# A change to a kernel

A Trainium2 kernel in raw Bass. Each change is traced through the code before it is run; then its result is given, and at the end why.

## The inputs

From the reference program:

~~~python
kernel_name = 'mk_conv_seq_d2_conv_nchw128_r4_8f1e76'
~~~

The reference program's inputs, by name, type and shape:

~~~text
x: float32 [8, 32, 32, 32]
L0_conv_ln1_g: float32 [32]
L0_conv_ln1_b: float32 [32]
L0_conv_scale: float32 [1]
L0_conv_q1: float32 [32, 32, 1, 1]
L0_conv_q3: float32 [32, 32, 3, 3]
L0_conv_k1: float32 [32, 32, 1, 1]
L0_conv_k3: float32 [32, 32, 3, 3]
L0_conv_v1: float32 [32, 32, 1, 1]
L0_conv_v3: float32 [32, 32, 3, 3]
L0_conv_o_w: float32 [32, 32, 1, 1]
L0_conv_ln2_g: float32 [32]
L0_conv_ln2_b: float32 [32]
L0_conv_g1: float32 [64, 32, 1, 1]
L0_conv_g3: float32 [64, 64, 3, 3]
L0_conv_i1: float32 [64, 32, 1, 1]
L0_conv_i3: float32 [64, 64, 3, 3]
L0_conv_r1: float32 [32, 64, 1, 1]
L1_conv_conv1_w: float32 [32, 32, 3, 3]
L1_conv_conv1_b: float32 [32]
L1_conv_conv2_w: float32 [32, 32, 3, 3]
L1_conv_conv2_b: float32 [32]
L1_conv_mask_w: float32 [32, 32, 3, 3]
L1_conv_mask_b: float32 [32]
L1_conv_q_w: float32 [32, 32, 1, 1]
L1_conv_q_b: float32 [32]
L1_conv_k_w: float32 [32, 32, 1, 1]
L1_conv_k_b: float32 [32]
L1_conv_v_w: float32 [32, 32, 1, 1]
L1_conv_v_b: float32 [32]
~~~

## The kernel

This version passes the check below. Parts that the changes do not touch are left out, as marked.

~~~python
from contextlib import ExitStack
import concourse.bass as bass
from concourse import mybir
F32 = mybir.dt.float32
BF16 = mybir.dt.bfloat16
ALU = mybir.AluOpType
ACT = mybir.ActivationFunctionType
AX = mybir.AxisListType
P = 128
B, C, H, W = 8, 32, 32, 32
PAIRS = B // 2
R = P // C
RH = H // R
BLK = RH * W
PW = W + 2
PLANE = (H + 2) * W
D = 4
EC = 64
EPS = 1e-5
# ... lines 20 to 22 left out
KH, KW = TH + 2, TW + 2
KEYS = KH * KW
TA, TB = RH // TH, W // TW
# ... lines 26 to 32 stand in the diff
V_END = V_OW + D * C
WD = W // D
SLOTS = D + 3
I_MEAN, I_SHIFT, I_MOMENT, I_WAIT, I_BLOCK_VAR, I_VAR, I_RSTD = range(7)
# ... lines 37 to 39 left out
        self.sem, self.counts, self.start = sem, counts, start
    def at(self, pair, k):
        assert k or self.start, self.sem
        return sum(self.counts[:pair]) + k + self.start
    def before(self, pair):
        return self.at(pair, 0)
    def done(self, pair):
        return self.at(pair, self.counts[pair])
def build(nc, x, shape_consts, vectors, w1_qkv, w3_qkv, w1_gi, w3_gi, conv_w, l1_qkv, r1_t, out):
    with ExitStack() as ctx:
        def sb(name, shape, dt=F32):
            return ctx.enter_context(nc.sbuf_tensor(name, shape, dt))
        def sem(name):
            return ctx.enter_context(nc.semaphore(name))
        signals = []
        def signal(name, per_pair, start=0):
            signals.append(Signal(sem(name), per_pair, start))
            return signals[-1]
        ps = ctx.enter_context(nc.psum_tensor("ps", [P, 8, BANK], F32))
        kc = sb("kc", [P, K_END])
        vec = sb("vec", [P, V_END])
        w1a = sb("w1a", [C, 3 * C])
# ... lines 62 to 68 stand in the diff
        w_bd = sb("w_bd", [P, 3, P])
        w_r1 = sb("w_r1", [P, 2, C])
        ident_bf = sb("ident_bf", [P, P], BF16)
# ... lines 72 to 75 left out
        neg_half = sb("neg_half", [P, 2 * RH])
        x_norm = sb("x_norm", [P, 2, BLK])
        x_res = sb("x_res", [P, 2, BLK])
        x1 = sb("x1", [P, 2, BLK])
        x2 = sb("x2", [P, 2, BLK])
        out_s = sb("out_s", [P, 2, BLK])
        ln1_out = sb("ln1_out", [P, SLOTS, 2, RH * WD])
# ... lines 83 to 93 stand in the diff
        v4 = sb("v4", [P, 2, BLK])
        sc_m = sb("sc_m", [P, 2 * D, C])
        sc_d = sb("sc_d", [P, 2 * D])
        sm = sb("sm", [P, 4, 2 * D])
        mix_p = sb("mix_p", [P, 2, D, C])
# ... lines 99 to 106 left out
        inorm_v = sb("inorm_v", [P, 7, 2])
# ... lines 108 to 117 left out
        p_t = sb("p_t", [P, UNITS // 2 * R, 2, TH * TW])
        out1 = sb("out1", [P, 2 * BLK])
        res = sb("res", [P, 2 * BLK])
        pv = sb("pv", [P, 2 * BLK])
        dif = sb("dif", [P, 2 * BLK])
# ... lines 123 to 135 stand in the diff
        copies[2] = {"dve": [(3, r) for r in range(R)], "act": [(2, r) for r in range(R)],
# ... lines 137 to 147 stand in the diff
        g_qkt_sb = signal("qkt_in_sbuf", 2)
        g_v4 = signal("v4_in_psum", 1, start=1)
        g_v4_sb = signal("v4_in_sbuf", 1)
# ... lines 151 to 155 left out
        g_x1 = signal("x1_done", 1)
        g_i = signal("gate_info_in_psum", 4, start=1)
# ... lines 158 to 194 left out
        x_dram, out_dram = [t.rearrange("n p m -> p n m") for t in (x, out)]
        def is_first(pair):
            return pair == 0
# ... lines 198 to 207 left out
        def plane(t):
            return t[:, :, :].rearrange("p i (y x) -> p i y x", x=W)
        def shift_copies(copy, src, planes, s, row_blocks):
            cut_left, cut_right = max(1 - s, 0), max(s - 1, 0)
            n = W - cut_left - cut_right
            for r in row_blocks:
                ins = copy(plane(planes)[C * s:C * s + C, :, 1 + RH * r:1 + RH * r + RH, cut_left:cut_left + n],
# ... lines 215 to 225 stand in the diff
            return ins
        def slots_free(engine, pair):
            if pair > 1:
                engine.wait_ge(g_v4.sem, g_v4.done(pair - 2))
        Z_LN1 = 4
        Z_PADS = Z_LN1 + 7
        W_QKV, W_ALL = 3, 8
        @block.sync
        def _(sp):
# ... lines 235 to 246 stand in the diff
                sp.dma_start(w_r1[EC * h:EC * h + EC, h, :], r1_t).then_inc(s_diag, 16)
            for g in signals:
                if g.start:
                    sp.sem_inc(g.sem, g.start)
            def ln1_planes(pair):
                slots_free(sp, pair)
                sp.wait_ge(g_ln[0].sem, g_ln[0].done(pair))
                for s, r in copies[pair]["dma"]:
                    sp.dma_start(slot_planes(pair, s, r), slots_of(s, r)).then_inc(planes_by["ln1"]["dma"].sem, 16)
            def halo(pair):
                sp.wait_ge(g_xm.sem, g_xm.done(pair))
                sp.dma_start(xm[C:P, :, 0, :], xm[0:P - C, :, RH, :]).then_inc(g_halo.sem, 16)
                sp.dma_start(xm[0:P - C, :, RH + 1, :], xm[C:P, :, 1, :]).then_inc(g_halo.sem, 16)
            def store(pair):
# ... lines 261 to 268 stand in the diff
                    sp.wait_ge(g_x1.sem, g_x1.done(pair - 1))
                load(x_res, g_x, pair)
            def step(pair, norm):
# ... lines 272 to 274 left out
                halo(pair)
                if norm:
                    ln1_planes(pair + 3)
# ... lines 278 to 284 stand in the diff
            load_res(1)
            ln1_planes(2)
            step(0, True)
            step(PAIRS - 3, False)
            but_last, last = PAIRS - 2, PAIRS - 1
# ... lines 290 to 293 left out
            sp.wait_ge(g_out.sem, g_out.done(last))
        @block.gpsimd
        def _(pool):
            nc.gpsimd.memset(neg_half[:, :], -0.5).then_inc(s_zero, 1)
# ... lines 298 to 303 stand in the diff
                nc.gpsimd.tensor_tensor(ln_s[n][:, 3, :], ln_s[n][:, 2, :], neg_half[:, :], ALU.pow)\
                  .then_inc(rs.sem, 1)
            def inorm_rstd(pair):
                pool.wait_ge(g_in.sem, g_in.at(pair, 7))
                nc.gpsimd.tensor_tensor(inorm_v[:, I_RSTD, :], inorm_v[:, I_VAR, :], neg_half[:, 0:2], ALU.pow)\
                  .then_inc(g_inr.sem, 1)
            def scaled_weights(pair):
# ... lines 311 to 317 stand in the diff
            def residual(pair):
                g = g_res
                pool.wait_ge(g_xm.sem, g_xm.at(pair, 1))
                pool.wait_ge(g_fin.sem, g_fin.before(pair))
                nc.gpsimd.tensor_tensor(omm[:, :], ones[:, :], msk[:, :], ALU.subtract).then_inc(g.sem, 1)
                pool.wait_ge(g_o1.sem, g_o1.done(pair))
                pool.wait_ge(g_x2.sem, g_x2.done(pair))
                nc.gpsimd.tensor_tensor(res[:, :], out1[:, :], flat(x2[:, :, :]), ALU.add).then_inc(g.sem, 1)
                pool.wait_ge(g.sem, g.at(pair, 1))
                nc.gpsimd.tensor_tensor(dif[:, :], omm[:, :], out1[:, :], ALU.mult).then_inc(g.sem, 1)
                pool.wait_ge(g.sem, g.at(pair, 3))
                nc.gpsimd.tensor_tensor(res[:, :], res[:, :], dif[:, :], ALU.subtract).then_inc(g.sem, 1)
            def final(pair):
                g = g_fin
                pool.wait_ge(g_pv_sb.sem, g_pv_sb.done(pair))
                nc.gpsimd.tensor_tensor(dif[:, :], pv[:, :], omm[:, :], ALU.mult).then_inc(g.sem, 1)
                pool.wait_ge(g.sem, g.at(pair, 1))
                pool.wait_ge(g_out.sem, g_out.before(pair))
                nc.gpsimd.tensor_tensor(flat(out_s[:, :, :]), dif[:, :], res[:, :], ALU.add).then_inc(g.sem, 1)
            def step(pair, norm):
                residual(pair)
                if norm:
                    rstd(0, pair + 3)
                rstd(1, pair + 2)
                inorm_rstd(pair + 1)
                scaled_weights(pair + 1)
                final(pair)
            def clear_rows(t, width):
# ... lines 346 to 353 stand in the diff
            clear_edges(sh_x2)
            clear_edges(sh_in)
            clear(xm)
# ... lines 357 to 363 stand in the diff
            rstd(0, 2)
            pool.wait_ge(s_diag, 16 * (1 + R + 2))
            rstd(1, 1)
# ... lines 367 to 369 left out
            step(PAIRS - 3, False)
            but_last, last = PAIRS - 2, PAIRS - 1
            residual(but_last)
            inorm_rstd(last)
            scaled_weights(last)
            final(but_last)
# ... lines 376 to 388 stand in the diff
                act.wait_ge(src_ready.sem, src_ready.done(pair))
                if name == "ln1":
                    slots_free(act, pair)
                    slot_copies(act_copy, pair, "act").then_inc(planes_by[name]["act"].sem, 1)
                else:
                    act.wait_ge(reader.sem, reader.before(pair))
                    shift_copies(act_copy, src, dst, 1, (R - 1,))
                    shift_copies(act_copy, src, dst, 2, range(R)).then_inc(planes_by[name]["act"].sem, 1)
            def qk_t_evac(pair, i):
                act.wait_ge(g_qkt.sem, g_qkt.at(pair, i + 1))
                act.wait_ge(g_gram.sem, g_gram.before(pair))
                nc.scalar.activation(qk_t[:, i, :], ps[:, i, :], ACT.Copy).then_inc(g_qkt_sb.sem, 1)
            def v4_evac(pair):
                act.wait_ge(g_v4.sem, g_v4.done(pair))
                act.wait_ge(g_y.sem, g_y.before(pair))
                nc.scalar.activation(v4[:, :, :].rearrange("p i m -> p (i m)"), ps[:, 2, :], ACT.Copy)\
                  .then_inc(g_v4_sb.sem, 1)
            def load_exp_table():
                nc.scalar.activation(table_in[:, :], vec[:, V_SCALE:V_SCALE + 1], ACT.Exp)
            def head_exp(pair):
                act.wait_ge(g_score.sem, g_score.at(pair, 5))
                nc.scalar.activation(sm[:, 2, :], sm[:, 1, :], ACT.Exp).then_inc(g_pexp.sem, 1)
            def gelu(pair, n):
                act.wait_ge(g_i.sem, g_i.at(pair, n + 1))
                act.wait_ge(g_gi.sem, g_gi.before(pair))
                nc.scalar.activation(gate[EC:P, n, :], ps[0:EC, GI_BANKS[n], :], ACT.Gelu).then_inc(g_gelu.sem, 1)
            def conv1_evac(pair, early=False):
                act.wait_ge(g_in.sem, g_in.at(pair, 1))
                act.wait_ge(g_act.sem, g_act.before(pair))
                nc.scalar.activation(hc[:, :, :].rearrange("p i m -> p (i m)"), ps[:, conv1_bank(early), :],
                                     ACT.Identity, bias=vec[:, V_BC1:V_BC1 + 1]).then_inc(g_c1_sb.sem, 1)
# ... lines 420 to 431 left out
            def q_evac(pair):
                act.wait_ge(g_q.sem, g_q.done(pair))
                act.wait_ge(g_s.sem, g_s.before(pair))
                for r in range(R // 2):
                    rows = slice(C * r, C * r + C)
# ... lines 437 to 460 left out
            def probs_t(pair):
                act.wait_ge(g_pv.sem, g_pv.before(pair))
                for t in range(2):
                    act.wait_ge(g_t.sem, g_t.at(pair, t + 1))
                    for h in range(2):
                        rows = slice(KSLOT * h, KSLOT * h + KSLOT)
# ... lines 467 to 474 left out
            def ln1_planes(pair):
                planes("ln1", ln1_out, sh_ln1, g_ln[0], g_v4, pair)
# ... lines 477 to 482 left out
            def step(pair, norm):
# ... lines 484 to 502 left out
                if norm:
                    ln1_planes(pair + 3)
                gelu(pair + 1, 2)
                gelu(pair + 1, 3)
                probs_t(pair)
                x2_planes(pair + 1)
# ... lines 509 to 539 stand in the diff
            load_exp_table()
            squares(1, last)
            conv1_evac(but_last)
# ... lines 543 to 562 left out
            key_windows(last)
            window_exp(last)
            out1_evac(last, True)
# ... lines 566 to 577 stand in the diff
                for d in range(2):
                    nc.vector.tensor_copy(w_qk[:, :, d, :, :].rearrange("p y m o -> p m y o"), qk_f[:, d])\
                      .then_inc(s_wready, 1)
                nc.vector.tensor_copy(w_v[:, :, :], ps[:, 2, 0:3 * C].rearrange("p (y o) -> p y o", o=C))\
                  .then_inc(s_wready, 1)
            def other_constants():
                dve.wait_ge(s_fold, 2)
                gi_f = ps[0:3 * C, 1, 0:6 * EC].rearrange("p (m y o) -> p m y o", m=2, o=EC)
                nc.vector.tensor_copy(w_gi[:, :, :, :].rearrange("p y m o -> p m y o"), gi_f).then_inc(s_wready, 1)
                nc.vector.reciprocal(inv_scale[:, :], vec[:, V_SCALE:V_SCALE + 1]).then_inc(s_wready, 1)
                nc.vector.tensor_scalar(half_bm[:, :], vec[:, V_BM:V_BM + 1], 0.5, None, ALU.mult)\
                  .then_inc(s_wready, 1)
                dve.wait_ge(s_consts, 16)
                nc.vector.tensor_copy(ident_bf[:, :], kc[:, K_ID:K_ID + P]).then_inc(s_wready, 1)
                nc.vector.tensor_copy(win_bf[:, :], kc[:, K_WIN:K_END]).then_inc(s_wready, 1)
                dve.wait_ge(s_wready, W_ALL)
            def clear(*buffers):
                for t in buffers:
                    nc.vector.memset(t[:], 0.0).then_inc(s_late, 1)
            def ln_per_row(n, k):
# ... lines 598 to 603 stand in the diff
                nc.vector.reduce_sum(ln_s[n][:, 0, :], x3, AX.X).then_inc(g.sem, 1)
                dve.wait_ge(g.sem, g.at(pair, 1))
                nc.vector.scalar_tensor_tensor(out=ln_c[n][:, :, :], in0=ln_per_row(n, 0), scalar=1.0 / W, in1=x3,
                                               op0=ALU.mult, op1=ALU.subtract).then_inc(g.sem, 1)
# ... lines 608 to 610 left out
            def ln_var(n, pair):
                g, sq = g_ln[n], g_sq[n]
                dve.wait_ge(sq.sem, sq.done(pair))
                nc.vector.reduce_sum(ln_s[n][:, 1, :], ln_q[n][:, :, :], AX.X).then_inc(g.sem, 1)
                dve.wait_ge(g.sem, g.at(pair, 4))
                nc.vector.tensor_scalar(ln_s[n][:, 2, :], ln_s[n][:, 1, :], 1.0 / W, EPS, ALU.mult, ALU.add)\
                  .then_inc(g.sem, 1)
            def ln_apply(n, dst, name, pair):
                g, rs = g_ln[n], g_rs[n]
                dve.wait_ge(rs.sem, rs.done(pair))
# ... lines 621 to 624 left out
                by_col, centered = ln_per_col(2 * n + 1), ln_d[n][:, :, :]
                if n == 0:
                    to = dst[:, 1:1 + D, :, :].rearrange("p d i (y x) -> p d (i y) x", x=WD)
                    by_col, centered = [t.rearrange("p y (x d) -> p d y x", d=D) for t in (by_col, centered)]
                else:
                    to = dst[:, :, :].rearrange("p i (y x) -> p (i y) x", x=W)
                nc.vector.tensor_tensor(to, by_col, centered, ALU.subtract).then_inc(g.sem, 1)
            def ln1_neighbours(pair):
                g = g_ln[0]
                dve.wait_ge(g.sem, g.at(pair, 7))
                rows = ln1_out[:, :, :, :].rearrange("p d i (y x) -> p d (i y) x", x=WD)
                nc.vector.tensor_copy(rows[:, 0, :, 1:WD], rows[:, D, :, 0:WD - 1]).then_inc(g.sem, 1)
# ... lines 637 to 651 left out
            def ln1_center(pair):
                dve.wait_ge(g_xn.sem, g_xn.done(pair))
                ln_center(0, x_norm[:, :, :], pair)
            def ln1_apply(pair):
                ln_apply(0, ln1_out, "ln1", pair)
                ln1_neighbours(pair)
                planes("ln1", ln1_out, sh_ln1, g_ln[0], g_v4, pair)
# ... lines 659 to 708 left out
            def ln2_apply(pair):
                ln_apply(1, ln2_out, "ln2", pair)
                planes("ln2", ln2_out, sh_ln2, g_ln[1], g_i, pair)
# ... lines 712 to 828 left out
            def final(pair):
# ... lines 830 to 833 left out
                nc.vector.scalar_tensor_tensor(out=dif[:, :], in0=ps[:, 5, :], scalar=vec[:, V_BV:V_BV + 1],
                                               in1=omm[:, :], op0=ALU.add, op1=ALU.mult).then_inc(g.sem, 1)
                dve.wait_ge(g.sem, g.at(pair, 1))
                dve.wait_ge(g_out.sem, g_out.before(pair))
                nc.vector.tensor_tensor(flat(out_s[:, :, :]), dif[:, :], res[:, :], ALU.add).then_inc(g.sem, 1)
# ... lines 839 to 841 left out
            def step(pair, norm):
# ... lines 843 to 864 left out
                if norm:
                    ln1_apply(pair + 3)
                gated(pair + 1, 0)
                gated(pair + 1, 1)
# ... lines 869 to 900 stand in the diff
            x2_all(0)
            step(0, True)
            step(PAIRS - 3, False)
            but_last, last = PAIRS - 2, PAIRS - 1
# ... lines 905 to 933 left out
            window_softmax(last)
            window_probs(last)
            v_evac(last)
# ... lines 937 to 944 stand in the diff
                        at, q = 3 * C * (2 * d + m), C * (s + d)
                        nc.tensor.matmul(ps[q:q + C, 0, at:at + 3 * C], w1a[:, C * m:C * m + C],
                                         w3a[:, s, m, :], start=True, stop=True)
            for s in range(3):
# ... lines 949 to 954 stand in the diff
                                          w1b[:, C * m:C * m + C], w3b[:, s, m, :], start=True, stop=True)
            mm.then_inc(s_fold, 1)
            def stay_busy(n, bank, at=0):
                for _ in range(n):
                    nc.tensor.matmul(ps[:, bank, at:BANK], busy[:, 0:P], busy[:, 0:BANK - at],
                                     start=True, stop=True)
            def block_conv(planes, bank, weight):
                for dy in range(3):
                    for r in range(R):
                        mm = nc.tensor.matmul(ps[C * r:C * r + C, bank, :], weight(dy),
                                              plane(planes)[:, :, RH * r + dy:RH * r + dy + RH, 0:W],
                                              start=(dy == 0), stop=(dy == 2))
                return mm
# ... lines 968 to 975 stand in the diff
                    for d in range(0, D, 2):
                        to = ps[:, i, 2 * P * h:2 * P * h + 2 * P]\
                            .rearrange("p (m d c) -> p d m c", m=2, d=D)[:, d:d + 2, :, :]
                        for dy in range(3):
                            y = H // 2 * h + dy
                            mm = nc.tensor.matmul(to, sh_ln1[pair % 2][:, d, i, WD * y:WD * y + P],
                                                  w_qk[:, dy, :, :, :].rearrange("p d m c -> p (d m c)"),
# ... lines 983 to 995 stand in the diff
                for i in range(2):
                    pe.wait_ge(g_qkt_sb.sem, g_qkt_sb.at(pair, i + 1))
                    t = qk_t[:, i, :].rearrange("p (h m k) -> p h m k", h=2, m=2)
                    for h in range(2):
                        mm = nc.tensor.matmul(ps[:, 3, P * i:P * i + P], t[:, h, 1, :], t[:, h, 0, :],
                                              start=(h == 0), stop=(h == 1))
                mm.then_inc(g_gram.sem, 1)
            def by_head(pair):
                pe.wait_ge(g_score.sem, g_score.at(pair, 2))
                nc.tensor.matmul(ps[:, 3, 2 * P:2 * P + 2 * D], kc[:, K_HEAD:K_HEAD + P], sc_d[:, :],
                                 start=True, stop=True).then_inc(g_rep.sem, 1)
            def attn_out(pair):
                pe.wait_ge(g_score.sem, g_score.done(pair))
                pe.wait_ge(g_v4_sb.sem, g_v4_sb.done(pair))
                for i in range(2):
                    mm = nc.tensor.matmul(ps[:, 3, BLK * i:BLK * i + BLK],
                                          mix[:, i, :, :].rearrange("p j o -> p (j o)"), v4[:, i, :],
                                          start=True, stop=True)
                mm.then_inc(g_y.sem, 1)
            def front_read(pair):
# ... lines 1016 to 1032 stand in the diff
                    mm = nc.tensor.matmul(ps[C * r:C * r + C, 1, :], w_r1[:, r // 2, :],
                                          gi[:, :, BLK * (r % 2):BLK * (r % 2) + BLK], start=True, stop=True)
                mm.then_inc(g_r1.sem, 1)
            def conv1(pair, early=False, busy_for=0):
# ... lines 1037 to 1040 left out
                block_conv(sh_x2, conv1_bank(early), lambda dy: w_conv[:, 0, dy, :]).then_inc(g_c1.sem, 1)
# ... lines 1042 to 1052 left out
            def refine_conv(k, bank):
                for i in range(2):
                    for dy in range(3):
                        for r in range(R):
                            mm = nc.tensor.matmul(ps[C * r:C * r + C, bank, BLK * i:BLK * i + BLK],
# ... lines 1058 to 1068 left out
            def window_q(pair):
                pe.wait_ge(g_xm.sem, g_xm.done(pair))
                for ia in range(2 * TA):
# ... lines 1072 to 1074 left out
                    mm = nc.tensor.matmul(ps[:, 4, P * ia:P * ia + P], w_bd[:, 0, :], rhs, start=True, stop=True)
                mm.then_inc(g_q.sem, 1)
            def window_k(pair, busy_for=0):
# ... lines 1078 to 1082 left out
                for i in range(2):
                    mm = nc.tensor.matmul(ps[:, 5 + i, 0:(RH + 2) * PW], w_bd[:, 1, :],
# ... lines 1085 to 1097 left out
            def window_scores(pair, busy_for=0):
# ... lines 1099 to 1101 left out
                for bank in range(2):
                    nc.tensor.matmul(ps[:, 5 + bank, 0:UPB * KEYS], ident_bf[:, :], win_bf[:, :],
                                     start=True, stop=False, skip_group_check=True)
                    for n in range(UPB):
                        u = UPB * bank + n
                        i, a, b = u // (TA * TB), u // TB % TA, u % TB
                        for r in range(0, R, 2):
                            mm = nc.tensor.matmul(ps[C * r:C * r + 2 * C, 5 + bank, KEYS * n:KEYS * n + KEYS],
# ... lines 1110 to 1112 left out
                    mm.then_inc(g_s.sem, 1)
            def probs_transposed(pair):
                for t in range(UNITS // 2):
# ... lines 1116 to 1118 left out
                    mm = nc.tensor.transpose(ps[:, (7, 4)[t // 4], P * (t % 4):P * (t % 4) + P],
                                             prob[:, 2 * t:2 * t + 2, :].rearrange("p u k -> p (u k)"),
                                             kc[:, K_ID:K_ID + P])
                    if t % 4 == 3:
                        mm.then_inc(g_t.sem, 1)
            def window_out(pair, busy_for=0):
                stay_busy(busy_for, 5)
                pe.wait_ge(g_t_sb.sem, g_t_sb.done(pair))
                for t in range(UNITS // 2):
                    i, a, b = t // (TA * TB // 2), t // (TB // 2) % TA, 2 * (t % (TB // 2))
                    for r in range(R):
                        o = ps[C * r:C * r + C, 5, :].rearrange("p (i a y b x) -> p i a b y x", i=2, a=TA, b=TB, x=TW)
                        mm = nc.tensor.matmul(o[:, i, a, b:b + 2, :, :], v_t[:, t, C * r:C * r + C],
                                              p_t[:, R * t + r, :, :].rearrange("p h m -> p (h m)"),
                                              start=True, stop=True)
                mm.then_inc(g_pv.sem, 1)
            def step(pair, norm):
# ... lines 1136 to 1145 left out
                by_head(pair + 2)
                conv2(pair)
                front_read(pair + 2)
                stay_busy(2 if norm else 5, 5)
                window_q(pair)
# ... lines 1151 to 1158 stand in the diff
                reduce_1(pair + 1)
# ... lines 1160 to 1192 stand in the diff
            attn_out(last)
            conv1(but_last, busy_for=2)
            stay_busy(6, 0)
            average_mean(but_last)
            stay_busy(1, 0)
# ... lines 1198 to 1207 stand in the diff
            window_scores(but_last)
            conv1(last, True)
            window_v(but_last)
            average_mean(last, True)
            stay_busy(1, 1)
# ... lines 1213 to 1260 left out
        "w3_qkv": np.stack([taps(L0[k]) for k in ("q3", "k3", "v3")], axis=2)
                    .transpose(1, 0, 2, 3, 4).reshape(C, 3, 3, 3 * C),
        "w1_gi": np.concatenate([L0[k].reshape(EC, C) for k in ("g1", "i1")], axis=1),
        "w3_gi": np.stack([taps(L0[k]) for k in ("g3", "i3")], axis=2)
                   .transpose(1, 0, 2, 3, 4).reshape(EC, 3, 2, 3 * EC),
        "conv_w": np.stack([taps(L1[k]).reshape(3 * C, 3, C) for k in ("conv1_w", "conv2_w", "mask_w")], axis=1),
# ... lines 1267 to 1279 left out
~~~

## The check

Each version is built for the chip and then run in the instruction-level simulator with its race detector on. The run must end, and the outputs must be finite and agree with the reference within bounds. A version can fail by a data race, a semaphore race, a deadlock, NaN or inf, wrong values, a read of memory that it has not written, or a refusal by the build. The simulator fills memory that was never written with NaN and refuses most reads of bytes that still belong to an earlier tile. The race detector takes semaphore waits and drains, with what follows from them, as order. Queue order serves between TensorE's matmuls and transposes, except in the row-tile case below; on another engine it does not order a compute instruction's write after an earlier compute instruction's read, whatever the distance. It also counts as data races, when nothing orders them, two engines on one PSUM bank and 32-partition quadrant, reads included; two matmuls from different row tiles of one tiling mode into one bank and quadrant; and two Pool instructions in which different Q7 cores both read or both write the same 16 partitions, the cores being counted from each operand's start partition. A wait on an engine's compute instruction covers its earlier compute instructions. Most reads of SBUF or PSUM bytes last written under another tensor's name are refused, padding included.

## Change 1, to the kernel above

~~~diff
--- before.py
+++ after.py
@@ -26,7 +26,7 @@
 UNITS = 2 * TA * TB
 UPB = UNITS // 2
 KSLOT = 64
-GI_BANKS = (1, 3, 2, 0)
+GI_BANKS = (1, 2, 0, 3)
 K_EQ, K_HEAD, K_SELJ, K_AVG, K_ID, K_WIN = 0, 32, 160, 164, 292, 420
 K_END = K_WIN + UPB * KEYS
 V_BC1, V_BC2, V_BM, V_BQ, V_BK, V_BV, V_SCALE, V_LN, V_OW = 0, 1, 2, 3, 4, 5, 6, 7, 7 + 4 * W
@@ -62,7 +62,7 @@
         w3a = sb("w3a", [C, 3, 3, 3 * C])
         w1b = sb("w1b", [EC, 2 * C])
         w3b = sb("w3b", [EC, 3, 2, 3 * EC])
-        w_conv = sb("w_conv", [P, 3, 3, C])
+        w_conv = sb("w_conv", [3 * C, 3, 3, C])
         w_qk = sb("w_qk", [P, 3, 2, 2, C])
         w_v = sb("w_v", [P, 3, C])
         w_gi = sb("w_gi", [3 * C, 3, 2, EC])
@@ -83,11 +83,11 @@
         ln2_out = sb("ln2_out", [P, 2, BLK])
         act_c = sb("act_c", [P, 2, BLK])
         act_in = sb("act_in", [P, 2, BLK])
-        w_in = sb("w_in", [P, 2, 2, 3, C])
+        w_in = sb("w_in", [3 * C, 2, 2, 3, C])
         sh_ln1 = [sb(f"sh_ln1_{n}", [P, D, 2, (H + 2) * WD]) for n in (1, 2)]
         sh_ln2 = sb("sh_ln2", [3 * C, 2, PLANE])
-        sh_x2 = sb("sh_x2", [P, 2, PLANE])
-        sh_in = sb("sh_in", [P, 2, PLANE])
+        sh_x2 = sb("sh_x2", [3 * C, 2, PLANE])
+        sh_in = sb("sh_in", [3 * C, 2, PLANE])
         ln_c, ln_d, ln_q = [[sb(f"{t}_{n}", [P, 2 * RH, W]) for n in (1, 2)] for t in ("ln_c", "ln_d", "ln_q")]
         ln_s = [sb(f"ln_s_{n}", [P, 4, 2 * RH]) for n in (1, 2)]
         qk_t = sb("qk_t", [P, 2, BANK])
@@ -123,13 +123,20 @@
         table_in = sb("table_in", [P, 1])
         busy = sb("busy", [P, BANK], BF16)
         s_consts, s_vec = sem("shape_consts_loaded"), sem("vectors_loaded")
-        s_w, s_diag = sem("fold_weights_loaded"), sem("other_weights_loaded")
+        s_w_qkv, s_w_gi = sem("qkv_weights_loaded"), sem("gate_info_weights_loaded")
+        s_diag, s_x0 = sem("other_weights_loaded"), sem("first_image_loaded")
         s_zero, s_zero_bd, s_late = sem("planes_cleared"), sem("weights_cleared"), sem("window_buffers_cleared")
         s_fold, s_wready = sem("folds_in_psum"), sem("constants_prepared")
         s_busy = sem("busy_operand_set")
         copies = [{"dve": [(3, r) for r in range(R)] + [(0, r) for r in range(R)],
                    "act": [(1, 3)] + [(2, r) for r in range(R)],
                    "dma": [(1, r) for r in range(3)]} for _ in range(PAIRS)]
+        image_copies = [{"dve": [(3, r) for r in range(R)] + [(0, r) for r in range(R)],
+                         "act": [(1, 2), (1, 3)] + [(2, r) for r in range(R)],
+                         "dma": [(1, r) for r in range(2)]},
+                        {"dve": [(3, r) for r in range(R)] + [(0, r) for r in range(3)],
+                         "act": [(1, 3)] + [(2, r) for r in range(R)],
+                         "dma": [(0, 3)] + [(1, r) for r in range(3)]}]
         copies[1] = {"dve": [(3, r) for r in range(R)] + [(0, 0), (0, 1)],
                      "act": [(1, 2), (1, 3)] + [(2, r) for r in range(R)],
                      "dma": [(0, 2), (0, 3), (1, 0), (1, 1)]}
@@ -137,11 +144,19 @@
                      "dma": [(s, r) for s in (0, 1) for r in range(R)]}
         g_xn = signal("x_for_norm_loaded", 16)
         g_x = signal("x_for_sum_loaded", 16)
-        g_ln = [signal("ln1_steps", 9), signal("ln2_steps", 7)]
-        g_sq = [signal("ln1_squares", 1), signal("ln2_squares", 1)]
-        g_rs = [signal("ln1_rstd", 1), signal("ln2_rstd", 1)]
+        later = [0] + [1] * (PAIRS - 1)
+        g_ln = [signal("ln1_steps", [9 * n for n in later]), signal("ln2_steps", 7)]
+        g_sq = [signal("ln1_squares", later), signal("ln2_squares", 1)]
+        g_rs = [signal("ln1_rstd", later), signal("ln2_rstd", 1)]
+        first = [1] + [0] * (PAIRS - 1)
+        g_im = [signal(f"ln1_image_{i}_steps", [9 * n for n in first]) for i in range(2)]
+        g_im_sq = [signal(f"ln1_image_{i}_squares", first) for i in range(2)]
+        g_im_rs = [signal(f"ln1_image_{i}_rstd", first) for i in range(2)]
+        image_planes_by = [{e: signal(f"ln1_image_{i}_planes_{e}", [n * (16 * len(c["dma"]) if e == "dma" else 1) for n in first])
+                            for e in ("dma", "dve", "act")} for i, c in enumerate(image_copies)]
         planes_by = {n: {e: signal(f"{n}_planes_{e}",
-                                   [16 * len(c["dma"]) for c in copies] if e == "dma" else 1, start=1)
+                                   [16 * len(c["dma"]) * (p > 0) for p, c in enumerate(copies)] if e == "dma"
+                                   else later if n == "ln1" else 1, start=1)
                          for e in (("dma",) if n == "ln1" else ()) + ("dve", "act")}
                      for n in ("ln1", "ln2", "x2", "in")}
         g_qkt = signal("qkt_in_psum", 2)
@@ -215,11 +230,15 @@
                            src[C * r:C * r + C, :, :].rearrange("p i (y x) -> p i y x", x=W)
                            [:, :, :, cut_right:cut_right + n])
             return ins
-        def slot_planes(pair, s, r):
+        def slot_planes(pair, s, r, images=slice(0, 2)):
             at = (1 + RH * r) * WD
-            return sh_ln1[pair % 2][C * s:C * s + C, :, :, at:at + RH * WD].rearrange("p d i m -> p (d i) m")
-        def slots_of(s, r):
-            return ln1_out[C * r:C * r + C, s:s + D, :, :].rearrange("p d i m -> p (d i) m")
+            return sh_ln1[pair % 2][C * s:C * s + C, :, images, at:at + RH * WD].rearrange("p d i m -> p (d i) m")
+        def slots_of(s, r, images=slice(0, 2)):
+            return ln1_out[C * r:C * r + C, s:s + D, images, :].rearrange("p d i m -> p (d i) m")
+        def image_slot_copies(copy, i, engine):
+            for s, r in image_copies[i][engine]:
+                ins = copy(slot_planes(0, s, r, slice(i, i + 1)), slots_of(s, r, slice(i, i + 1)))
+            return ins
         def slot_copies(copy, pair, engine):
             for s, r in copies[pair][engine]:
                 ins = copy(slot_planes(pair, s, r), slots_of(s, r))
@@ -235,12 +254,13 @@
             def load(dst, loaded, pair):
                 sp.dma_start(flat(dst[:, :, :]).unsqueeze(1), x_dram[:, bass.ts(pair, 1), :])\
                   .then_inc(loaded.sem, 16)
-            load(x_norm, g_xn, 0)
+            for i, loaded in enumerate((s_x0, g_xn.sem)):
+                sp.dma_start(x_norm[:, i:i + 1, :], x_dram[:, 0:1, BLK * i:BLK * i + BLK]).then_inc(loaded, 16)
             sp.dma_start(vec[:, :], vectors).then_inc(s_vec, 16)
-            sp.dma_start(w1b[:, :], w1_gi).then_inc(s_w, 16)
-            sp.dma_start(w3b[:, :, :, :], w3_gi).then_inc(s_w, 16)
-            sp.wait_ge(s_zero_bd, 3)
-            sp.dma_start(w_conv[0:3 * C, :, :, :], conv_w).then_inc(s_diag, 16)
+            sp.dma_start(w1b[:, :], w1_gi).then_inc(s_w_gi, 16)
+            sp.dma_start(w3b[:, :, :, :], w3_gi).then_inc(s_w_gi, 16)
+            sp.wait_ge(s_zero_bd, 2)
+            sp.dma_start(w_conv[:, :, :, :], conv_w).then_inc(s_diag, 16)
             for r in range(R):
                 sp.dma_start(w_bd[C * r:C * r + C, :, C * r:C * r + C], l1_qkv).then_inc(s_diag, 16)
             for h in range(2):
@@ -261,8 +281,14 @@
                 sp.wait_ge(g_fin.sem, g_fin.done(pair))
                 sp.dma_start(out_dram[:, bass.ts(pair, 1), :], flat(out_s[:, :, :]).unsqueeze(1))\
                   .then_inc(g_out.sem, 16)
+            def first_planes(i):
+                sp.wait_ge(g_im[i].sem, g_im[i].done(0))
+                for s, r in image_copies[i]["dma"]:
+                    sp.dma_start(slot_planes(0, s, r, slice(i, i + 1)), slots_of(s, r, slice(i, i + 1)))\
+                      .then_inc(image_planes_by[i]["dma"].sem, 16)
             def load_norm(pair):
-                sp.wait_ge(g_ln[0].sem, g_ln[0].at(pair - 1, 2))
+                for g in (g_im if pair == 1 else g_ln[0:1]):
+                    sp.wait_ge(g.sem, g.at(pair - 1, 2))
                 load(x_norm, g_xn, pair)
             def load_res(pair):
                 if not is_first(pair):
@@ -278,7 +304,8 @@
                 store(pair)
             load_norm(1)
             sp.wait_ge(s_zero, Z_LN1)
-            ln1_planes(0)
+            first_planes(0)
+            first_planes(1)
             load_res(0)
             ln1_planes(1)
             load_norm(2)
@@ -298,6 +325,11 @@
             nc.gpsimd.memset(ones[:, :], 1.0).then_inc(s_zero, 1)
             def clear(t, done=s_zero):
                 nc.gpsimd.memset(t[:], 0.0).then_inc(done, 1)
+            def first_rstd(i):
+                g, rs, rows = g_im[i], g_im_rs[i], slice(RH * i, RH * i + RH)
+                pool.wait_ge(g.sem, g.at(0, 5))
+                nc.gpsimd.tensor_tensor(ln_s[0][:, 3, rows], ln_s[0][:, 2, rows], neg_half[:, rows], ALU.pow)\
+                  .then_inc(rs.sem, 1)
             def rstd(n, pair):
                 g, rs = g_ln[n], g_rs[n]
                 pool.wait_ge(g.sem, g.at(pair, 5))
@@ -311,7 +343,7 @@
                 pool.wait_ge(g_inr.sem, g_inr.done(pair))
                 pool.wait_ge(g_c2.sem, g_c2.before(pair))
                 for i in range(2):
-                    by_channel = inorm_v[:, I_RSTD, i:i + 1].broadcast_to([P, 2 * 3 * C])
+                    by_channel = inorm_v[0:3 * C, I_RSTD, i:i + 1].broadcast_to([3 * C, 2 * 3 * C])
                     nc.gpsimd.tensor_tensor(w_in[:, i, :, :, :].rearrange("p k y o -> p (k y o)"),
                                             w_conv[:, 1:3, :, :].rearrange("p k y o -> p (k y o)"),
                                             by_channel, ALU.mult).then_inc(g_win.sem, 1)
@@ -346,8 +378,8 @@
                 nc.gpsimd.memset(t.rearrange("p n (y x) -> p n y x", x=width)[:, :, 0:H + 2:H + 1, :], 0.0)\
                   .then_inc(s_zero, 1)
             def clear_edges(t):
-                clear_rows(t[0:3 * C, :, :], W)
-                nc.gpsimd.memset(plane(t)[0:3 * C, :, 1:1 + H, 0:W:W - 1], 0.0).then_inc(s_zero, 1)
+                clear_rows(t[:, :, :], W)
+                nc.gpsimd.memset(plane(t)[:, :, 1:1 + H, 0:W:W - 1], 0.0).then_inc(s_zero, 1)
             for n in range(2):
                 clear_rows(sh_ln1[n][:, :, :, :].rearrange("p d i m -> p (d i) m"), WD)
             clear_edges(sh_ln2)
@@ -357,7 +389,8 @@
             clear(q_bd, s_late)
             clear(prob, s_late)
             pool.wait_ge(s_zero, 1)
-            rstd(0, 0)
+            first_rstd(0)
+            first_rstd(1)
             clear(p_t, s_late)
             rstd(0, 1)
             rstd(1, 0)
@@ -376,13 +409,20 @@
             residual(last)
         @block.scalar
         def _(act):
-            act.dma_start(w1a[:, :], w1_qkv).then_inc(s_w, 16)
-            act.dma_start(w3a[:, :, :, :], w3_qkv).then_inc(s_w, 16)
+            act.dma_start(w1a[:, :], w1_qkv).then_inc(s_w_qkv, 16)
+            act.dma_start(w3a[:, :, :, :], w3_qkv).then_inc(s_w_qkv, 16)
             act.dma_start(kc[:, :], shape_consts).then_inc(s_consts, 16)
             def squares(n, pair):
                 g, sq = g_ln[n], g_sq[n]
                 act.wait_ge(g.sem, g.at(pair, 2))
                 nc.scalar.activation(ln_q[n][:, :, :], ln_c[n][:, :, :], ACT.Square).then_inc(sq.sem, 1)
+            def first_squares(i):
+                g, sq, rows = g_im[i], g_im_sq[i], slice(RH * i, RH * i + RH)
+                act.wait_ge(g.sem, g.at(0, 2))
+                nc.scalar.activation(ln_q[0][:, rows, :], ln_c[0][:, rows, :], ACT.Square).then_inc(sq.sem, 1)
+            def first_planes(i):
+                act.wait_ge(g_im[i].sem, g_im[i].done(0))
+                image_slot_copies(act_copy, i, "act").then_inc(image_planes_by[i]["act"].sem, 1)
             def act_copy(o, i):
                 return nc.scalar.activation(o, i, ACT.Copy)
             def planes(name, src, dst, src_ready, reader, pair):
@@ -509,31 +549,33 @@
                 pv_evac(pair)
             act.wait_ge(s_vec, 16)
             load_exp_table()
-            squares(0, 0)
+            first_squares(0)
+            first_squares(1)
             act.wait_ge(s_zero, Z_LN1)
-            ln1_planes(0)
+            first_planes(0)
+            first_planes(1)
+            qk_t_evac(0, 0)
             squares(0, 1)
-            qk_t_evac(0, 0)
             qk_t_evac(0, 1)
+            head_exp(0)
+            v4_evac(0)
             ln1_planes(1)
-            v4_evac(0)
-            head_exp(0)
             squares(1, 0)
             qk_t_evac(1, 0)
+            squares(0, 2)
             qk_t_evac(1, 1)
             act.wait_ge(s_zero, Z_PADS)
             ln2_planes(0)
             v4_evac(1)
             head_exp(1)
-            squares(0, 2)
             gelu(0, 0)
+            ln1_planes(2)
             gelu(0, 1)
-            ln1_planes(2)
             gelu(0, 2)
             gelu(0, 3)
             x2_planes(0)
             act.wait_ge(s_wready, W_ALL)
-            act.wait_ge(s_late, 7)
+            act.wait_ge(s_late, 5)
             step(0, True)
             step(PAIRS - 3, False)
             but_last, last = PAIRS - 2, PAIRS - 1
@@ -566,12 +608,10 @@
             probs_t(last)
         @block.vector
         def _(dve):
-            for t in (w_bd, w_r1, w_conv, ps[:, 0, 0:12 * C], ps[:, 2, 0:3 * C]):
+            for t in (w_bd, w_r1, ps[:, 0, 0:12 * C], ps[:, 2, 0:3 * C]):
                 nc.vector.memset(t[:], 0.0).then_inc(s_zero_bd, 1)
             nc.vector.memset(ln1_out[:, :, :, :], 0.0).then_inc(s_zero_bd, 1)
             nc.vector.memset(busy[:, :], 1.0).then_inc(s_busy, 1)
-            nc.vector.memset(sh_x2[3 * C:P, :, :], 0.0).then_inc(s_late, 1)
-            dve.wait_ge(s_vec, 16)
             def folded_qkv():
                 dve.wait_ge(s_fold, 1)
                 qk_f = ps[:, 0, 0:12 * C].rearrange("p (d m y o) -> p d m y o", d=2, m=2, o=C)
@@ -598,6 +638,48 @@
                 return ln_s[n][:, k, :].unsqueeze(2).broadcast_to([P, 2 * RH, W])
             def ln_per_col(k):
                 return vec[:, V_LN + W * k:V_LN + W * k + W].unsqueeze(1).broadcast_to([P, 2 * RH, W])
+            def first_per_row(k, i):
+                return ln_s[0][:, k, RH * i:RH * i + RH].unsqueeze(2).broadcast_to([P, RH, W])
+            def first_per_col(k):
+                return vec[:, V_LN + W * k:V_LN + W * k + W].unsqueeze(1).broadcast_to([P, RH, W])
+            def first_center(i):
+                g, rows = g_im[i], slice(RH * i, RH * i + RH)
+                dve.wait_ge(*((g_xn.sem, g_xn.done(0)) if i else (s_x0, 16)))
+                x3 = x_norm[:, i, :].rearrange("p (y x) -> p y x", x=W)
+                nc.vector.reduce_sum(ln_s[0][:, 0, rows], x3, AX.X).then_inc(g.sem, 1)
+                dve.wait_ge(g.sem, g.at(0, 1))
+                nc.vector.scalar_tensor_tensor(out=ln_c[0][:, rows, :], in0=first_per_row(0, i), scalar=1.0 / W,
+                                               in1=x3, op0=ALU.mult, op1=ALU.subtract).then_inc(g.sem, 1)
+            def first_var(i):
+                g, sq, rows = g_im[i], g_im_sq[i], slice(RH * i, RH * i + RH)
+                dve.wait_ge(sq.sem, sq.done(0))
+                nc.vector.reduce_sum(ln_s[0][:, 1, rows], ln_q[0][:, rows, :], AX.X).then_inc(g.sem, 1)
+                dve.wait_ge(g.sem, g.at(0, 3))
+                nc.vector.tensor_scalar(ln_s[0][:, 2, rows], ln_s[0][:, 1, rows], 1.0 / W, EPS, ALU.mult, ALU.add)\
+                  .then_inc(g.sem, 2)
+            def first_scale(i):
+                g, rows = g_im[i], slice(RH * i, RH * i + RH)
+                dve.wait_ge(g.sem, g.at(0, 2))
+                nc.vector.tensor_tensor(ln_d[0][:, rows, :], ln_c[0][:, rows, :], first_per_col(0), ALU.mult)\
+                  .then_inc(g.sem, 1)
+            def first_apply(i):
+                g, rs, rows = g_im[i], g_im_rs[i], slice(RH * i, RH * i + RH)
+                dve.wait_ge(g.sem, g.at(0, 6))
+                dve.wait_ge(rs.sem, rs.done(0))
+                nc.vector.tensor_tensor(ln_d[0][:, rows, :], ln_d[0][:, rows, :], first_per_row(3, i), ALU.mult)\
+                  .then_inc(g.sem, 1)
+                dve.wait_ge(g.sem, g.at(0, 7))
+                to = ln1_out[:, 1:1 + D, i, :].rearrange("p d (y x) -> p d y x", x=WD)
+                by_col, centered = [t.rearrange("p y (x d) -> p d y x", d=D)
+                                    for t in (first_per_col(1), ln_d[0][:, rows, :])]
+                nc.vector.tensor_tensor(to, by_col, centered, ALU.subtract).then_inc(g.sem, 1)
+                dve.wait_ge(g.sem, g.at(0, 8))
+                rows = ln1_out[:, :, i, :].rearrange("p d (y x) -> p d y x", x=WD)
+                nc.vector.tensor_copy(rows[:, 0, :, 1:WD], rows[:, D, :, 0:WD - 1])
+                nc.vector.tensor_copy(rows[:, D + 1:SLOTS, :, 0:WD - 1], rows[:, 1:SLOTS - D, :, 1:WD])\
+                  .then_inc(g.sem, 1)
+                dve.wait_ge(g.sem, g.done(0))
+                image_slot_copies(nc.vector.tensor_copy, i, "dve").then_inc(image_planes_by[i]["dve"].sem, 1)
             def ln_center(n, src, pair):
                 g = g_ln[n]
                 x3 = src.rearrange("p i (y x) -> p (i y) x", x=W)
@@ -869,32 +951,38 @@
                 gated(pair + 1, 2)
                 gated(pair + 1, 3)
                 x2_all(pair + 1)
-            ln1_center(0)
-            ln_var(0, 0)
-            dve.wait_ge(s_zero_bd, 6)
+            first_center(0)
+            first_center(1)
+            first_var(0)
+            dve.wait_ge(s_vec, 16)
+            first_scale(0)
+            first_var(1)
+            first_scale(1)
+            dve.wait_ge(s_zero_bd, 5)
             folded_qkv()
             dve.wait_ge(s_zero, Z_LN1)
-            ln1_apply(0)
+            first_apply(0)
+            first_apply(1)
             ln1_center(1)
             ln_var(0, 1)
             other_constants()
-            clear(sh_in[3 * C:P, :, :], ps[:, 4, :], ps[:, 7, :])
-            ln1_apply(1)
             head_scores(0)
             head_max(0)
             head_mix(0)
+            ln1_apply(1)
             ln2_center(0)
             ln_var(1, 0)
+            ln1_center(2)
+            clear(ps[:, 4, :], ps[:, 7, :])
             dve.wait_ge(s_zero, Z_PADS)
+            ln2_apply(0)
             head_scores(1)
-            ln2_apply(0)
+            ln_var(0, 2)
             head_max(1)
-            ln1_center(2)
             head_mix(1)
-            ln_var(0, 2)
-            dve.wait_ge(s_late, 7)
+            dve.wait_ge(s_late, 5)
+            ln1_apply(2)
             gated(0, 0)
-            ln1_apply(2)
             gated(0, 1)
             gated(0, 2)
             gated(0, 3)
@@ -937,8 +1025,8 @@
             final(last)
         @block.tensor
         def _(pe):
-            pe.wait_ge(s_w, 64)
-            pe.wait_ge(s_zero_bd, 5)
+            pe.wait_ge(s_w_qkv, 32)
+            pe.wait_ge(s_zero_bd, 4)
             for d in range(2):
                 for m in range(2):
                     for s in range(3):
@@ -949,6 +1037,7 @@
                 mm = nc.tensor.matmul(ps[C * s:C * s + C, 2, 0:3 * C], w1a[:, 2 * C:3 * C], w3a[:, s, 2, :],
                                       start=True, stop=True)
             mm.then_inc(s_fold, 1)
+            pe.wait_ge(s_w_gi, 32)
             for m in range(2):
                 for s in range(3):
                     mm = nc.tensor.matmul(ps[C * s:C * s + C, 1, 3 * EC * m:3 * EC * m + 3 * EC],
@@ -968,8 +1057,14 @@
             def planes_ready(name, pair):
                 for g in planes_by[name].values():
                     pe.wait_ge(g.sem, g.done(pair))
+            def image_planes_ready(i):
+                for g in image_planes_by[i].values():
+                    pe.wait_ge(g.sem, g.done(0))
             def qk(pair, i, halves=(0, 1)):
-                planes_ready("ln1", pair)
+                if is_first(pair):
+                    image_planes_ready(i)
+                else:
+                    planes_ready("ln1", pair)
                 if i == 1 and not is_first(pair):
                     pe.wait_ge(g_x2.sem, g_x2.before(pair - 1))
                 for h in halves:
@@ -983,13 +1078,14 @@
                                                   start=(dy == 0), stop=(dy == 2), skip_group_check=True)
                 if 1 in halves:
                     mm.then_inc(g_qkt.sem, 1)
-            def v_by_head(pair):
-                for dy in range(3):
+            def v_by_head(pair, rows=range(3)):
+                for dy in rows:
                     for d in range(D):
                         mm = nc.tensor.matmul(ps[C * d:C * d + C, 2, :], w_v[:, dy, :],
                                               sh_ln1[pair % 2][:, d, :, WD * dy:WD * dy + WD * H],
                                               start=(dy == 0), stop=(dy == 2))
-                mm.then_inc(g_v4.sem, 1)
+                if 2 in rows:
+                    mm.then_inc(g_v4.sem, 1)
             def gram(pair):
                 if not is_first(pair):
                     pe.wait_ge(g_x1.sem, g_x1.done(pair - 1))
@@ -1016,17 +1112,18 @@
                 pe.wait_ge(g_qkt_sb.sem, g_qkt_sb.done(pair))
                 pe.wait_ge(g_v4_sb.sem, g_v4_sb.done(pair))
                 pe.wait_ge(g_score.sem, g_score.at(pair, 3))
-            def gate_info(pair, i):
+            def gate_info(pair, n):
                 xs = plane(sh_ln2)
+                for dy in range(3):
+                    y = H // 2 * (n % 2) + dy
+                    mm = nc.tensor.matmul(ps[:, GI_BANKS[n], :], w_gi[:, dy, :, :].rearrange("p m o -> p (m o)"),
+                                          xs[:, n // 2, y:y + H // 2, 0:W], start=(dy == 0), stop=(dy == 2))
+                mm.then_inc(g_i.sem, 1)
+            def gate_info_image(pair, i):
                 planes_ready("ln2", pair)
                 pe.wait_ge(g_x1.sem, g_x1.done(pair))
-                for h in range(2):
-                    for dy in range(3):
-                        y = H // 2 * h + dy
-                        mm = nc.tensor.matmul(ps[:, GI_BANKS[2 * i + h], :],
-                                              w_gi[:, dy, :, :].rearrange("p m o -> p (m o)"),
-                                              xs[:, i, y:y + H // 2, 0:W], start=(dy == 0), stop=(dy == 2))
-                    mm.then_inc(g_i.sem, 1)
+                gate_info(pair, 2 * i)
+                gate_info(pair, 2 * i + 1)
             def reduce_1(pair):
                 pe.wait_ge(g_gi.sem, g_gi.done(pair))
                 for r in range(R):
@@ -1151,8 +1248,8 @@
                 window_k(pair, busy_for=4)
                 window_scores(pair, busy_for=3)
                 window_v(pair)
-                gate_info(pair + 1, 0)
-                gate_info(pair + 1, 1)
+                gate_info_image(pair + 1, 0)
+                gate_info_image(pair + 1, 1)
                 probs_transposed(pair)
                 if norm:
                     stay_busy(4, 6)
@@ -1160,33 +1257,40 @@
                 window_out(pair)
             pe.wait_ge(s_busy, 1)
             stay_busy(10, 5)
-            pe.wait_ge(g_ln[0].sem, g_ln[0].done(0))
+            for i in range(2):
+                if i:
+                    pe.wait_ge(s_fold, 2)
+                    pe.wait_ge(s_wready, W_QKV)
+                else:
+                    pe.wait_ge(g_im[0].sem, g_im[0].done(0))
+                    stay_busy(3, 5)
+                    pe.wait_ge(s_wready, W_QKV)
+                qk(0, i)
+            gram(0)
+            v_by_head(0, (0,))
+            pe.wait_ge(s_consts, 16)
+            by_head(0)
+            v_by_head(0, (1, 2))
             stay_busy(4, 5)
-            pe.wait_ge(s_wready, W_QKV)
-            qk(0, 0)
-            pe.wait_ge(s_fold, 2)
-            pe.wait_ge(s_wready, W_QKV + 1)
-            qk(0, 1)
-            gram(0)
-            v_by_head(0)
-            pe.wait_ge(s_consts, 16)
+            attn_out(0)
             stay_busy(4, 5)
-            by_head(0)
             qk(1, 0)
-            attn_out(0)
             qk(1, 1)
             gram(1)
             v_by_head(1)
-            by_head(1)
-            stay_busy(14, 5)
-            front_read(1)
             pe.wait_ge(s_wready, W_ALL)
             pe.wait_ge(s_diag, 16 * (1 + R + 2))
+            planes_ready("ln2", 0)
+            pe.wait_ge(g_x1.sem, g_x1.done(0))
             gate_info(0, 0)
             gate_info(0, 1)
+            by_head(1)
+            front_read(1)
+            gate_info(0, 2)
+            gate_info(0, 3)
             stay_busy(4, 5)
             reduce_1(0)
-            pe.wait_ge(s_late, 7)
+            pe.wait_ge(s_late, 5)
             step(0, True)
             step(PAIRS - 3, False)
             but_last, last = PAIRS - 2, PAIRS - 1
@@ -1198,10 +1302,10 @@
             average_var(but_last)
             mask_conv(but_last, busy_for=22)
             conv2(but_last)
-            gate_info(last, 0)
+            gate_info_image(last, 0)
             window_q(but_last)
             window_k(but_last)
-            gate_info(last, 1)
+            gate_info_image(last, 1)
             pe.wait_ge(g_o1.sem, g_o1.done(but_last))
             stay_busy(4, 7)
             reduce_1(last)
~~~

### Trace

1. Hunks in order.
- `GI_BANKS` becomes (1, 2, 0, 3).
- `w_conv`, `w_in`, `sh_x2` and `sh_in` shrink from 128 to 96 partitions.
- `s_w` splits into `s_w_qkv` and `s_w_gi`; `s_x0`, `image_copies`, `g_im`, `g_im_sq`, `g_im_rs` and `image_planes_by` are new. The pair-0 counts of `g_ln[0]`, `g_sq[0]`, `g_rs[0]` and `planes_by["ln1"]` become 0.
- `slot_planes`/`slots_of` take an image slice; `image_slot_copies` is added.
- SP: x for pair 0 comes in two halves; `s_zero_bd` wait goes 3 to 2; `first_planes`; `load_norm(1)` waits on both `g_im`.
- Pool: `first_rstd`, 96-partition `w_in` scaling and edge clears.
- ACT: `first_squares`, `first_planes`, reordered prologue, `s_late` 7 to 5.
- DVE: two memset sources gone from the start, `first_*` helpers, `s_vec` wait moved, `s_zero_bd` 6 to 5, prologue reordered, `sh_in` clear removed.
- PE: split weight waits, image waits in `qk`, split `v_by_head`, `gate_info` per half, prologue reordered, `W_QKV + 1` gone.

2. Setup counts. `s_zero_bd`: `w_bd`, `w_r1`, bank 0, bank 2 give 4, `ln1_out` makes 5. SP waits 2, PE 4, DVE 5: each matches. `s_late`: `ps[:, 4]`, `ps[:, 7]`, `q_bd`, `prob`, `p_t` make 5. `s_zero`: `neg_half`, `ones` and two `clear_rows` are 4; 2+2+2+1 more give `Z_PADS` = 11.

3. 96-partition buffers. `w_conv` is filled whole by one DMA, and `w_in` by Pool through `inorm_v[0:3 * C]` broadcast to 192. `block_conv` then contracts 96 against 96. `shift_copies` writes s = 0..2, partitions 0..95, and the edges are cleared over the same range. No unwritten row remains in the operands printed.

4. `g_im` steps per image: centre gives 1, 2; `reduce_sum` gives 3; `tensor_scalar` adds 2 to reach 5; `first_scale` 6; multiply 7; subtract 8; the second neighbour copy 9. `first_rstd` waits for 5, which needs the +2 even if the scale's increment is counted (3+1 = 4). `done(0)` = 9 agrees. The Trainium skill says compute semaphores step by 1 without saying that 2 is refused; this does not settle anything.

5. `image_copies`: image 0 has 8 DVE + 6 ACT + 2 DMA = 16 blocks; image 1 has 7 + 5 + 4 = 16. DMA counts are 32 and 64, and `image_planes_ready` waits for all. Every (s, r) is present once.

6. Can `ln1_apply(1)` overwrite `ln1_out` while image-0/1 planes are still being read? `planes_by["ln1"].before(1)` is now just the start value, 1, so no protection comes from that. The DVE order now puts `head_scores(0)` ahead of `ln1_apply(1)`. `head_mix(0)` needs ACT's `head_exp(0)`, which stands after `qk_t_evac(0, 1)`. That evacuation waits for `g_qkt`, which follows `image_planes_ready(0)` and `(1)` on PE. The chain holds without the left-out body of `ln_apply`, given that `head_mix` uses the exponentials.

7. Reuse of `ln_s`, `ln_c`, `ln_d`, `ln_q` by pair 1: `first_apply` waits at 6, 7 and 8 for both images and on `rs.done(0)`, so earlier DVE readers are complete. `squares(0, 1)` waits for `g_ln[0].at(1, 2)`, a DVE instruction after both `first_var` reductions. Closed.

8. PSUM bank 1 in the prologue. PE's second fold writes `ps[C * s:C * s + C, 1, 3 * EC * m:...]`, and DVE reads it in `other_constants`: `gi_f = ps[0:3 * C, 1, 0:6 * EC]`, then `tensor_copy(w_gi..., gi_f).then_inc(s_wready, 1)`. That copy is the fourth `s_wready` increment; `folded_qkv` gives two for `w_qk` and one for `w_v`, so `W_QKV` = 3.
   The removed PE line was `pe.wait_ge(s_wready, W_QKV + 1)` in front of `qk(0, 1)`. The new loop at i = 1 does `pe.wait_ge(s_fold, 2)` and `pe.wait_ge(s_wready, W_QKV)`. `qk(0, 1)` writes `ps[:, i, ...]`, bank 1, all partitions.

9. Does another wait cover the `w_gi` copy? `qk(0, 1)` also waits for `image_planes_by[1]`. Its DVE signal comes at the end of `first_apply(1)`; the DVE program continues `ln1_center(1)`, `ln_var(0, 1)`, and only then `other_constants()`. The ACT and DMA signals depend on `g_im[1]` only. The `not is_first(pair)` wait is skipped for pair 0. So nothing orders the DVE read of bank 1 before the PE write.
   Timing makes it worse: `ln_var(0, 1)` needs ACT's `squares(0, 1)`, which sits behind `qk_t_evac(0, 0)`, so DVE cannot reach the copy until `qk(0, 0)` is done, when PE is already on `qk(0, 1)`. The Trainium skill gives a simultaneous access of two engines to one bank and quadrant as a collision, and PE in-order execution does not help against DVE. The values in `w_gi` would be ruined as well.

10. Bank 2 later. `gate_info(0, 1)` writes `GI_BANKS[1]` = 2 before `by_head(1)` and `front_read(1)`. `v_by_head(1)` left V there for ACT's `v4_evac(1)`. The waits before `gate_info(0, 1)` are `s_wready`, `s_diag`, `planes_ready("ln2", 0)` and `g_x1.done(0)`. ACT's `ln2_planes(0)` comes before `v4_evac(1)`, so its signal does not cover that read; the `g_v4_sb.done(pair)` wait is in `front_read(1)`, one step too late. This is a second unordered pair, PE write against ACT read.

11. Deadlock check of the prologue: `qk(0, 0)` needs `first_apply(0)` and `folded_qkv`, both ahead of anything that waits on it; `squares(0, 1)` needs `qk(0, 0)` only; Pool's `rstd(0, 1)`, `(1, 0)`, `(0, 2)` match DVE's order. No cycle appears in the printed lines.

12. Weighing: the bank 1 conflict in step 9 is met first and holds on every schedule, with bank 2 of step 10 behind it. The wrong `w_gi` values are a consequence that would appear only later. The race detector is expected to report an unordered PE write and DVE read in bank 1.

Verdict before the run: it fails with a data race (chance of passing: 3 in 100).

### Result

The version failed with a data race.

~~~text
PsumBankConflict: PSUM bank conflict (core 0): DVE READ(ps) and the earlier PE WRITE(ps) both use PSUM bank 1, partitions 0-31, and nothing orders them: the earlier instruction is PE instruction #58 and engine DVE is only synchronized with PE instructions through #46.
Prior Instruction I-1557 :  PE Matmult out=[dt.float32@ps_set+832:[[4096, 128], [32, 2], [128, 2], [1, 32]]] in=[dt.float32@w_qk_set+256:[[384, 128], [1, 128]], dt.float32@sh_ln1_1_set+1504:[[2176, 128], [1, 128]]] start_tensor_calc=False stop_tensor_calc=True tile_size=(128, 128) tile_position=(0, 0)  update:S[qkt_in_psum]++1
Current Instruction I-788 : DVE TensorCopy wait:S[folds_in_psum]>=2 out=[dt.float32@w_gi_set:[[384, 96], [64, 2], [128, 3], [1, 64]]] in=[dt.float32@ps_set+512:[[4096, 96], [1, 384]]]  update:S[constants_prepared]++1
~~~

## Trying a fix

Steps 8 and 9 found this: PE #58, I-1557, is `qk(0, 1)` writing bank 1, and DVE I-788 is the `w_gi` copy, synchronized only through PE #46. The wait must be `W_QKV + 1` again. Step 10's bank 2 pair needs `g_v4_sb.done(1)` before `gate_info(0, 1)`.

~~~diff
--- before.py
+++ after.py
@@ -1261,5 +1261,5 @@
                 if i:
                     pe.wait_ge(s_fold, 2)
-                    pe.wait_ge(s_wready, W_QKV)
+                    pe.wait_ge(s_wready, W_QKV + 1)
                 else:
                     pe.wait_ge(g_im[0].sem, g_im[0].done(0))
@@ -1284,4 +1284,5 @@
             pe.wait_ge(g_x1.sem, g_x1.done(0))
             gate_info(0, 0)
+            pe.wait_ge(g_v4_sb.sem, g_v4_sb.done(1))
             gate_info(0, 1)
             by_head(1)
~~~

The fourth `s_wready` increment is the `w_gi` copy, which needs `qk(0, 0)` but not `qk(0, 1)`, so the stricter wait should not deadlock. `v4_evac(1)` needs only `v_by_head(1)`, `attn_out(0)` and ACT and DVE work that does not wait for `gate_info(0, 1)`. The main risk is the new `GI_BANKS` order against left-out users of banks 0, 2 and 3 in the steps and the tail. Chance of passing: 77 in 100.

The patched version passed the check.

The run confirms that the patched version passes; it was not run on a chip, and neither wait was tested alone. Both waits supply order that the reads need. `qk(0, 1)` now comes after `ln_var(0, 1)`, which stands before the `w_gi` copy on DVE. "The wait must be" is too strong: copying `w_gi` before `first_apply(1)` would also order it. The forecast's "needs only" is false: `v4_evac(1)` also follows SP's `load_norm(2)` and Pool's edge clears.

## Why change 1 failed

Two engines may not use one PSUM bank and 32-partition quadrant without order; the check states the rule, and the Trainium skill's PSUM page gives the simultaneous case. Before the change, `pe.wait_ge(s_wready, W_QKV + 1)` protected bank 1, and `front_read(1)`, with its `g_v4_sb` wait, stood before the gate matmuls. A chip would be harmed: `start=True` matmuls can overwrite the fold before the copy, spoiling `w_gi`, and overlap raises a collision.

The trace in hindsight. Step 9 decided it, with step 8 naming the lost wait. These two phrases are false. Step 9's "depend on `g_im[1]` only" is false: ACT and SP also wait `s_zero` for `Z_LN1`; this orders nothing against the `w_gi` copy. Step 11's "`squares(0, 1)` needs `qk(0, 0)` only" is false: it also waits for `g_ln[0].at(1, 2)` from DVE's `ln1_center(1)`, as step 7 says; that makes no cycle. The counts in steps 2, 4 and 5 recount correctly.

Step 6 leans on the left-out body of `head_mix`. The failing run reported bank 1 but not step 10's bank 2 fault, which was not run alone. The printed code supports it, and the patched version closes it with `pe.wait_ge(g_v4_sb.sem, g_v4_sb.done(1))` before `gate_info(0, 1)`.

To carry over. When a wait on a counted semaphore is lowered, find which increments it no longer covers, and whether their instructions access a PSUM bank and quadrant, or other bytes, that the waiting engine goes on to use; if so, look for another wait that orders the two. When bank assignments or issue order change too, repeat this for each bank's earlier readers and writers on other engines.
